# A change to a kernel

A Trainium2 kernel in raw Bass. Each change is traced through the code before it is run; then its result is given, and at the end why.

## The kernel

This version passes the check below. Parts that the changes do not touch are left out, as marked.

~~~python
import concourse.bass as bass
from concourse import mybir
from contextlib import ExitStack
def macaron_block_kernel(nc, x, ln_gamma, ln_beta, w_qkv, w_out, b_out, w_gate, w_up, w_down, out):
    fp32, fp32r, bf16, i32 = mybir.dt.float32, mybir.dt.float32r, mybir.dt.bfloat16, mybir.dt.int32
    ALU, ACT, AX = mybir.AluOpType, mybir.ActivationFunctionType, mybir.AxisListType
    P = 128
    BATCH, SEQ, D = x.shape
    assert D == P
    QT = SEQ // P
    INNER = w_out.shape[1]
    DH = 64
    HEADS = INNER // DH
    PAIRS = HEADS // 2
    HID = w_gate.shape[0]
    HJ = HID // P
    SCALE_INT8 = 1.0 / 127.0
# ... lines 18 to 20 left out
    WJ = 3 * HJ
    NPREP = 13
    POFF = [0, P, 3 * P, 6 * P]
    PCOLS = 10 * P
    TOFF = [P, 5 * P, 8 * P, 10 * P]
# ... lines 26 to 29 left out
    x_v = x.rearrange("b (t p) d -> p (b t) d", p=P)
    out_v = out.rearrange("b (t p) d -> p (b t) d", p=P)
    ctx = ExitStack()
    with ctx:
        def sb(name, shape, dt=fp32):
            return ctx.enter_context(nc.sbuf_tensor(name, shape, dt))
        def sem(name):
            return ctx.enter_context(nc.semaphore(name))
        ident = sb("ident", [P, P])
        ident_bf = sb("ident_bf", [P, P], bf16)
        mask_bf = sb("mask_bf", [P, 2 * P], bf16)
        zero_bf = sb("zero_bf", [P, SEQ], bf16)
        minus_half = sb("minus_half", [P, QT])
        gamma = sb("gamma", [P, 1])
        beta = sb("beta", [P, 1])
        bout = sb("bout", [P, 1])
        wqkv_sb = sb("wqkv_sb", [P, 3 * INNER // P, P])
        wo_sb = sb("wo_sb", [P, INNER])
        wffn_i = sb("wffn_i", [P, WJ * P], i32)
        wffn_f = sb("wffn_f", [P, WJ * P])
        wffn_hi = sb("wffn_hi", [P, WJ * P], fp32r)
        wffn_lo = sb("wffn_lo", [P, WJ * P], fp32r)
        woT = sb("woT", [P, INNER])
        m_hi = sb("m_hi", [P, HEADS * P], fp32r)
        m_lo = sb("m_lo", [P, HEADS * P], fp32r)
        n_hi = sb("n_hi", [P, HEADS * P], fp32r)
        n_lo = sb("n_lo", [P, HEADS * P], fp32r)
        xres = sb("xres", [P, BATCH * QT, D])
        xa_hi = sb("xa_hi", [P, BATCH * SEQ], fp32r)
        xa_lo = sb("xa_lo", [P, BATCH * SEQ], fp32r)
        KINDS = ("ffn", "outer", "inner")
        bnst = {k: sb(f"bnst_{k}", [P, QT, 6]) for k in KINDS}
# ... lines 62 to 69 stand in the diff
        silu_g = sb("silu_g", [P, 2, SEQ])
        h_f = sb("h_f", [P, 2, SEQ])
        h_hi = sb("h_hi", [P, HJ, SEQ], fp32r)
        h_lo = sb("h_lo", [P, HJ, SEQ], fp32r)
        yT = sb("yT", [P, SEQ])
        xa_f = sb("xa_f", [P, SEQ])
        m_st = sb("m_st", [P, 2, 2 * P], fp32r)
        xs = sb("xs", [P, 2, SEQ], fp32r)
        t_hi = [sb(f"t_hi{h}", [P, SEQ], fp32r) for h in range(2)]
        t_lo = [sb(f"t_lo{h}", [P, SEQ], fp32r) for h in range(2)]
        u_hi = sb("u_hi", [P, QT, 2, P], fp32r)
        u_lo = sb("u_lo", [P, QT, 2, P], fp32r)
        negm = [sb(f"negm{h}", [P, QT]) for h in range(2)]
        rsum = [sb(f"rsum{h}", [P, QT]) for h in range(2)]
        rrec = [sb(f"rrec{h}", [P, QT]) for h in range(2)]
        prob = [wqkv_sb[:, :, :].rearrange("p r d -> p (r d)")[:, h * PCOLS:(h + 1) * PCOLS] for h in range(2)]
        pt_hi = [sb(f"pt_hi{h}", [P, TCOLS], fp32r) for h in range(2)]
        pt_lo = [sb(f"pt_lo{h}", [P, TCOLS], fp32r) for h in range(2)]
        bank = [ctx.enter_context(nc.psum_tensor(f"bank{i}", [P, SEQ], fp32)) for i in range(8)]
        b_xT, b_g, b_u, b_d, b_back, b_xa = bank[0], bank[1:3], bank[3:5], bank[5], bank[6], bank[7]
        b_s01, b_s2, b_s3 = bank[0], bank[1], bank[2]
        b_t = [bank[3], bank[4]]
# ... lines 92 to 98 stand in the diff
        s_st = {k: sem(f"stats_{k}") for k in KINDS}
        s_mv = {k: sem(f"meanvar_{k}") for k in KINDS}
# ... lines 101 to 107 stand in the diff
        s_bk, s_x1 = sem("ffn_back"), sem("ffn_added")
        s_xaT, s_xaf, s_xah, s_xal = sem("xa_psum"), sem("xa_f"), sem("xa_hi"), sem("xa_lo")
        s_mst, s_xs = sem("m_staged"), sem("xs_staged")
        s_t, s_u, s_xhi, s_xlo = sem("t_done"), sem("u_done"), sem("tu_hi"), sem("tu_lo")
        s_s, s_max, s_exp, s_rc, s_nrm = sem("scores"), sem("maxima"), sem("exps"), sem("recips"), sem("probs")
        s_T, s_phi, s_plo, s_pv = sem("probsT"), sem("pt_hi"), sem("pt_lo"), sem("pv")
        s_y, s_yb, s_fin = sem("attn_yT"), sem("attn_back"), sem("attn_added")
        s_out = sem("stored")
        s_held = sem("held")
        def four_heads(t, i):
            return t[:, :].rearrange("p (g k h c) -> p g k h c", g=2, k=4, h=2)[:, i // 2, :, i % 2, :]
        def four(b):
            return b[:, :].rearrange("p (k c) -> p k c", k=4)
        def seq_slice(t, b):
            return t[:, bass.ds(b * SEQ, SEQ)]
        def tiles(b):
            return xres[:, bass.ds(b * QT, QT), :]
        def attention_loop(eng, pair):
            pair(0, 0, tail=False)
            with eng.Fori(0, BATCH - 1) as b:
                with eng.Fori(1, PAIRS) as j:
                    pair(b, b * PAIRS + j)
                pair(b + 1, b * PAIRS + PAIRS, done=b)
            with eng.Fori(1, PAIRS - 1) as j:
                pair(BATCH - 1, j + (BATCH - 1) * PAIRS)
            pair(BATCH - 1, BATCH * PAIRS - 1, nxt=False)
        def ffn_phase(step, eng, m0, tail_steps):
            attn = tail_steps is not None
            last = BATCH - 1
# ... lines 137 to 160 stand in the diff
                if not isinstance(n, int):
                    sp.wait_ge(s_t, 2 * n)
                sp.dma_start(m_st[:, 0, :].bitcast(fp32), m_hi[:, bass.ds(j * 2 * P, 2 * P)].bitcast(fp32)).then_inc(s_mst, 16)
                sp.dma_start(m_st[:, 1, :].bitcast(fp32), m_lo[:, bass.ds(j * 2 * P, 2 * P)].bitcast(fp32)).then_inc(s_mst, 16)
            def stage_x(b):
                if not isinstance(b, int):
                    sp.wait_ge(s_u, 2 * PAIRS * b)
                sp.dma_start(xs[:, 0, :].bitcast(fp32), seq_slice(xa_hi, b).bitcast(fp32)).then_inc(s_xs, 16)
                sp.dma_start(xs[:, 1, :].bitcast(fp32), seq_slice(xa_lo, b).bitcast(fp32)).then_inc(s_xs, 16)
            stage_m(0, 0)
            stage_x(0)
            with sp.Fori(1, PAIRS) as j:
                stage_m(j, j)
            with sp.Fori(1, BATCH) as b:
                stage_m(0, b * PAIRS)
                stage_x(b)
                with sp.Fori(1, PAIRS) as j:
                    stage_m(j, b * PAIRS + j)
            with sp.Fori(0, BATCH) as c:
                sp.wait_ge(s_x1, c + (BATCH + 1))
                sp.dma_start(out_v[:, bass.ds(c * QT, QT), :], tiles(c)).then_inc(s_out, 16)
            sp.wait_ge(s_out, 16 * BATCH)
        @block.gpsimd
        def _(pool):
            pool.memset(ident[:, :], 0.0).then_inc(s_ident, 1)
            pool.memset(mask_bf[:, :], 0.0).then_inc(s_mask, 1)
            pool.wait_ge(s_ident, 1)
            pool.affine_select(out=ident[:, :], in_=ident[:, :], compare_op=ALU.not_equal, fill=1.0,
                               base=0, pattern=[[-1, P]], channel_multiplier=1).then_inc(s_ident, 1)
            pool.wait_ge(s_mask, 1)
            pool.affine_select(out=mask_bf[:, :], in_=mask_bf[:, :], compare_op=ALU.is_ge, fill=MASKED,
                               base=0, pattern=[[-1, 2 * P]], channel_multiplier=1).then_inc(s_mask, 1)
            pool.wait_ge(s_ident, 2)
            pool.tensor_copy(ident_bf[:, :], ident[:, :]).then_inc(s_mask, 1)
            pool.memset(zero_bf[:, :], 0.0).then_inc(s_zero, 1)
            for h in range(2):
                pool.memset(pt_hi[h][:, 0:P].bitcast(fp32), 0.0).then_inc(s_zero, 1)
# ... lines 198 to 217 stand in the diff
                    cols = prob[h][:, POFF[q]:POFF[q] + P * (q + 1)]
                    pool.wait_ge(s_rc, 4 * k + (i + 1))
                    pool.sem_inc(s_held, 1)
                    pool.tensor_scalar(cols, cols, rrec[h][:, q:q + 1], 1.0, ALU.mult, ALU.mult).then_inc(s_nrm, 1)
# ... lines 222 to 260 stand in the diff
                    act.activation(four_heads(m_hi, i), four(bank[i + 3]), ACT.Copy, scale=SM_SCALE).then_inc(s_ph, 1)
                for i in range(2):
                    act.wait_ge(s_pp, i + 8)
                    act.activation(woT[:, i * SEQ:(i + 1) * SEQ], bank[i][:, :], ACT.Copy).then_inc(s_ph, 1)
            def prepare_n():
                for i in range(4):
# ... lines 267 to 272 stand in the diff
            ffn_phase(ffn_step, act, 0, (prepare_m_wo, prepare_n))
            def pt_split(h, k, groups):
                if groups[0] == 0 and (not isinstance(k, int) or k > 1):
                    act.wait_ge(s_pv, k - 1)
                for g in groups:
                    off, w = TGROUPS[g][0], P * len(TGROUPS[g][1])
                    act.wait_ge(s_T, 3 * k + (g + 1))
                    act.activation(pt_hi[h][:, off:off + w], b_t[g % 2][:, 0:w], ACT.Copy).then_inc(s_phi, 1)
            def softmax(h, k):
                if not isinstance(k, int) or k > 1:
                    act.wait_ge(s_T, 3 * k - 3)
                for i, q in enumerate((3, 2, 1, 0)):
                    sbank, off, _ = SBANK[q]
                    act.wait_ge(s_max, 3 * k + min(i + 1, 3))
                    act.activation(prob[h][:, POFF[q]:POFF[q] + P * (q + 1)], sbank[:, off:off + P * (q + 1)],
                                   ACT.Exp, bias=negm[h][:, q:q + 1], scale=1.0,
                                   accum_out=rsum[h][:, q:q + 1]).then_inc(s_exp, 1)
            def attn_y(b):
                act.wait_ge(s_pv, HEADS * (b + 1))
                act.activation(yT[:, :], b_y[:, :], ACT.Identity, bias=bout[:, :], scale=1.0).then_inc(s_y, 1)
            def scores_side(m):
                for h in range(2):
                    act.wait_ge(s_t, 2 * m + (h + 1))
# ... lines 296 to 301 stand in the diff
                softmax(0, 2 * n)
                if tail:
# ... lines 304 to 314 stand in the diff
                    scores_side(n + 1)
                pt_split(1, 2 * n + 1, (0, 1))
            scores_side(0)
            attention_loop(act, pair)
            pt_split(1, BATCH * HEADS - 1, (2,))
            attn_y(BATCH - 1)
            first_input(BATCH)
# ... lines 322 to 335 stand in the diff
                    last = dve.bn_stats(bnst[k][:, t, :], src(t))
                last.then_inc(s_st[k], 1)
                dve.wait_ge(s_st[k], i + 1)
                dve.sem_inc(s_held, 1)
                for t in range(QT):
# ... lines 341 to 355 stand in the diff
                return tiles(chunk).rearrange("p t d -> p (t d)")
            def input_lo(m):
                dve.wait_ge(s_xh, m + 1)
                dve.tensor_tensor(xT_lo[:, :], b_xT[:, :], xT_hi[:, :].bitcast(fp32), ALU.subtract).then_inc(s_xl, 1)
            def hidden(m, j):
                dve.wait_ge(s_silu, HJ * m + (j + 1))
                dve.wait_ge(s_up, HJ * m + (j + 1))
                dve.tensor_tensor(h_f[:, j % 2, :], silu_g[:, j % 2, :], b_u[j % 2][:, :], ALU.mult).then_inc(s_h, 1)
            def hidden_lo(m, j):
# ... lines 365 to 377 stand in the diff
                                             ALU.mult, ALU.add).then_inc(s_x1, 1)
                if cur:
                    hidden_lo(m, 0)
                if prev and attn:
                    dve.wait_ge(s_x1, c)
# ... lines 383 to 393 stand in the diff
                    input_lo(m + 1)
                if cur:
                    hidden_lo(m, 2)
                if prev2:
                    if not isinstance(c, int) or c > 2:
                        dve.wait_ge(s_xal, c - 2)
# ... lines 400 to 412 stand in the diff
                    dve.scalar_tensor_tensor(four_heads(m_lo, i), four(bank[i + 3]), SM_SCALE,
                                             four_heads(m_hi, i).bitcast(fp32), ALU.mult, ALU.subtract).then_inc(s_pl, 1)
            def prepare_n():
                for i in range(4):
# ... lines 417 to 426 stand in the diff
                    off, w = TGROUPS[g][0], P * len(TGROUPS[g][1])
                    dve.wait_ge(s_phi, 3 * k + (g + 1))
                    dve.tensor_tensor(pt_lo[h][:, off:off + w], b_t[g % 2][:, 0:w],
                                      pt_hi[h][:, off:off + w].bitcast(fp32), ALU.subtract).then_inc(s_plo, 1)
            def maxima(h, k, q):
                rows, i, src = {3: (slice(3, 4), 1, b_s3[:, :]), 2: (slice(2, 3), 2, b_s2[:, 0:3 * P]),
                                1: (slice(0, 2), 3, b_s01[:, :].rearrange("p (q k) -> p q k", q=2))}[q]
                dve.wait_ge(s_s, 3 * k + i)
                dve.tensor_reduce(negm[h][:, rows], src, axis=AX.X, op=ALU.max, negate=True).then_inc(s_max, 1)
# ... lines 436 to 447 stand in the diff
            def attn_add(b):
                dve.wait_ge(s_yb, b + 1)
                dve.tensor_tensor(tiles(b).rearrange("p t d -> p (t d)"), b_t[1][:, :],
                                  tiles(b).rearrange("p t d -> p (t d)"), ALU.add).then_inc(s_fin, 1)
            def scores_side(m):
                for h in range(2):
                    dve.wait_ge(s_xhi, 4 * m + (h + 1))
                    dve.tensor_tensor(t_lo[h][:, :], b_x[h][:, :], t_hi[h][:, :].bitcast(fp32),
# ... lines 456 to 469 stand in the diff
                    scores_side(n + 1)
                pt_split(1, 2 * n + 1, (0, 1))
# ... lines 472 to 482 stand in the diff
            def split_product(dst, lhs, rhs, start=True, stop=True):
                pe.matmul(dst, lhs[0], rhs[1], start=start, stop=False)
                pe.matmul(dst, lhs[1], rhs[0], start=False, stop=False)
                return pe.matmul(dst, lhs[0], rhs[0], start=False, stop=stop)
            pe.wait_ge(s_ident, 2)
# ... lines 488 to 497 stand in the diff
                return last
            def ffn_input(m):
                pe.wait_ge(s_xn["ffn"], m + 1)
                transpose4(b_xT, lambda t: xn["ffn"][:, t, :]).then_inc(s_xT, 1)
            def ffn_w(part, j):
                cols = slice((part * HJ + j) * P, (part * HJ + j + 1) * P)
                return wffn_hi[:, cols], wffn_lo[:, cols]
            def gate_up(m, j):
                if j >= 2:
                    pe.wait_ge(s_h, HJ * m + (j - 1))
                split_product(b_g[j % 2][:, :], ffn_w(0, j), (xT_hi[:, :], xT_lo[:, :])).then_inc(s_gate, 1)
                split_product(b_u[j % 2][:, :], ffn_w(1, j), (xT_hi[:, :], xT_lo[:, :])).then_inc(s_up, 1)
            def down(m, j):
                pe.wait_ge(s_hl, HJ * m + (j + 1))
                last = split_product(b_d[:, :], ffn_w(2, j), (h_hi[:, j, :], h_lo[:, j, :]),
# ... lines 513 to 519 stand in the diff
                if prev:
                    pe.wait_ge(s_yT, m)
                    transpose4(b_back, lambda t: yT[:, t * P:(t + 1) * P]).then_inc(s_bk, 1)
                if cur:
                    gate_up(m, 1)
                    gate_up(m, 2)
                if nxt:
                    ffn_input(m + 1)
                if cur:
                    down(m, 0)
                    down(m, 1)
                if prev2:
                    pe.wait_ge(s_xn["inner"], c - 1)
                    if not isinstance(c, int) or c > 2:
                        pe.wait_ge(s_xaf, c - 2)
                    transpose4(b_xa, lambda t: xn["inner"][:, t, :]).then_inc(s_xaT, 1)
                if cur:
                    down(m, 2)
            def head_rows(part, head):
                return wqkv_sb[DH * (head % 2):DH * (head % 2) + DH, part * PAIRS + head // 2, :]
            def heads_of(i):
# ... lines 541 to 547 stand in the diff
                                         start=True, stop=True)
                    last.then_inc(s_pp, 1)
                for i in range(2):
                    for k in range(4):
                        last = pe.transpose(bank[i][:, k * P:(k + 1) * P],
                                            wo_sb[:, (4 * i + k) * P:(4 * i + k + 1) * P], ident[:, :])
                    last.then_inc(s_pp, 1)
            def prepare_n():
                pe.wait_ge(s_ph, 9)
                for i in range(4):
                    pe.wait_ge(s_pl, i + 4)
                    for k, head in enumerate(heads_of(i)):
                        half = slice(DH * (head % 2), DH * (head % 2) + DH)
                        last = pe.matmul(bank[i + 3][:, k * P:(k + 1) * P], head_rows(2, head),
# ... lines 562 to 567 stand in the diff
            pe.wait_ge(s_mask, 3)
            pe.wait_ge(s_zero, 6)
            def transpose_probs(h, k, groups, done=None):
                for g in groups:
                    if g == 0:
                        pe.wait_ge(s_nrm, 4 * k + 4)
                        if not isinstance(k, int) or k > 0:
                            pe.wait_ge(s_plo, 3 * k)
                    if g == 1 and done is not None:
                        pe.wait_ge(s_fin, done + 1)
                    if g == 2:
                        pe.wait_ge(s_plo, 3 * k + 1)
                    blocks = TGROUPS[g][1]
                    for i, (kt, q) in enumerate(blocks):
                        last = pe.transpose(b_t[g % 2][:, i * P:(i + 1) * P],
                                            prob[h][:, POFF[q] + kt * P:POFF[q] + (kt + 1) * P], ident[:, :])
                    last.then_inc(s_T, 1)
            def scores(h, b, n, tiles_of):
                k = 2 * n + h
                pe.wait_ge(s_xlo, 4 * n + (h + 1))
                for q in tiles_of:
                    sbank, off, w = SBANK[q]
                    if q > 0 and (not isinstance(k, int) or k > 0):
                        pe.wait_ge(s_exp, 4 * k - 4 + {3: 1, 2: 2, 1: 4}[q])
                    keys = bass.ds(b * SEQ, w)
                    split_product(sbank[:, off:off + w], (t_hi[h][:, q * P:(q + 1) * P], t_lo[h][:, q * P:(q + 1) * P]),
                                  (xa_hi[:, keys], xa_lo[:, keys]), stop=False)
                    last = pe.matmul(sbank[:, off + q * P:off + w], ident_bf[:, :], mask_bf[:, 0:w - q * P],
                                     start=False, stop=True)
                    if q != 1:
                        last.then_inc(s_s, 1)
            def probs_values(h, k, n, first=False, last_of_seq=False, done=None):
                pe.wait_ge(s_plo, 3 * k + 3)
                if h == 0:
                    pe.wait_ge(s_xlo, 4 * n + 4)
                if first:
                    if done is not None:
                        pe.wait_ge(s_y, done + 1)
                    pe.matmul(b_y[:, :], zero_bf[:, 0:P], zero_bf[:, :], start=True, stop=False)
                for kt in range(QT):
                    if kt < QT - 1:
                        q0 = kt * P
                        cols = [pt[h][:, TOFF[kt]:TOFF[kt] + SEQ - q0] for pt in (pt_hi, pt_lo)]
                    else:
                        q0 = (QT - 2) * P
                        cols = [pt[h][:, :].rearrange("p (a c) -> p a c", c=P)[:, 0:TOFF[kt] // P + 1:TOFF[kt] // P, :]
                                for pt in (pt_hi, pt_lo)]
                    dst = b_y[:, q0:SEQ]
                    if kt == QT - 1:
                        dst = dst.rearrange("p (a c) -> p a c", c=P)
                    u = (u_hi[:, kt, h, :], u_lo[:, kt, h, :])
                    last = split_product(dst, u, cols, start=False, stop=False)
                if last_of_seq:
                    last = pe.matmul(b_y[:, :], zero_bf[:, 0:P], zero_bf[:, :], start=False, stop=True)
                last.then_inc(s_pv, 1)
            def values(b, n, cols):
                pe.wait_ge(s_xs, 32 * (b + 1))
                for i in range(2):
                    pe.wait_ge(s_xlo, 4 * n + (i + 1))
                    for kt in (2 * i, 2 * i + 1):
                        rows = slice(kt * P, (kt + 1) * P)
                        last = split_product(b_x[i][:, (kt % 2) * 2 * P:(kt % 2 + 1) * 2 * P],
                                             (xs[:, 0, rows], xs[:, 1, rows]), (n_hi[:, cols], n_lo[:, cols]))
                    last.then_inc(s_u, 1)
            def attn_back():
                transpose4(b_t[1], lambda t: yT[:, t * P:(t + 1) * P]).then_inc(s_yb, 1)
            def scores_side(b, m):
                pe.wait_ge(s_mst, 32 * (m + 1))
                for h in range(2):
                    if not isinstance(m, int) or m > 0:
                        pe.wait_ge(s_xlo, 4 * m - 1 + h)
                    cols = slice(h * P, (h + 1) * P)
                    split_product(b_x[h][:, :], (m_st[:, 0, cols], m_st[:, 1, cols]),
                                  (seq_slice(xa_hi, b), seq_slice(xa_lo, b))).then_inc(s_t, 1)
            def pair(b, n, tail=True, done=None, nxt=True):
                scores(0, b, n, (3, 2))
                if tail:
                    transpose_probs(1, 2 * n - 1, (2,))
                scores(0, b, n, (1, 0))
                values(b, n, bass.ds((n % PAIRS) * 2 * P, 2 * P))
                if tail:
                    probs_values(1, 2 * n - 1, n - 1, last_of_seq=done is not None)
                transpose_probs(0, 2 * n, (0, 1))
                scores(1, b, n, (3, 2))
                transpose_probs(0, 2 * n, (2,))
                scores(1, b, n, (1, 0))
                if done is not None:
                    pe.wait_ge(s_plo, 6 * n + 2)
                    pe.wait_ge(s_y, done + 1)
                    attn_back()
                if nxt:
                    scores_side((n + 1) // PAIRS, n + 1)
                probs_values(0, 2 * n, n, first=done is not None or not tail, done=done)
                transpose_probs(1, 2 * n + 1, (0, 1), done)
            scores_side(0, 0)
            attention_loop(pe, pair)
# ... lines 664 to 672 stand in the diff
def kernel(**inputs):
    import numpy as _np
    import concourse.bacc as _bacc
    from concourse import mybir as _mybir
    from concourse.bass_utils import run_bass_kernel_spmd as _run
    nc = _bacc.Bacc("TRN2", target_bir_lowering=False, num_devices=1)
    arrays, args = {}, []
    for name in _INS:
        a = _np.ascontiguousarray(inputs[name])
        arrays[f"in_{name}_dram"] = a
        args.append(nc.dram_tensor(f"in_{name}_dram", a.shape, _mybir.dt.from_np(a.dtype), kind="ExternalInput").ap())
    shape = arrays["in_L0_attn_x_dram"].shape
    args.append(nc.dram_tensor("out_0_dram", shape, _mybir.dt.float32, kind="ExternalOutput").ap())
    macaron_block_kernel(nc, *args)
    r = _run(nc, [arrays], core_ids=[0])
    return r.results[0]["out_0_dram"]
~~~

## The check

Each version is built for the chip and then run in the instruction-level simulator with its race detector on. The run must end, and the outputs must be finite and agree with the reference within bounds. A version can fail by a data race, a semaphore race, a deadlock, NaN or inf, wrong values, a read of memory that it has not written, or a refusal by the build. The simulator fills memory that was never written with NaN and refuses most reads of bytes that still belong to an earlier tile.

## Change 1, to the kernel above

~~~diff
--- before.py
+++ after.py
@@ -62,8 +62,8 @@
         bnmv = {k: sb(f"bnmv_{k}", [P, QT, 2]) for k in KINDS}
         vareps = {k: sb(f"vareps_{k}", [P, QT]) for k in KINDS}
         rstd = {k: sb(f"rstd_{k}", [P, QT]) for k in KINDS}
-        negmean = sb("negmean", [P, QT])
-        nmr = sb("nmr", [P, QT])
+        negmean = {k: sb(f"negmean_{k}", [P, QT]) for k in KINDS}
+        nmr = {k: sb(f"nmr_{k}", [P, QT]) for k in KINDS}
         xn = {k: sb(f"xn_{k}", [P, QT, D]) for k in KINDS}
         xT_hi = sb("xT_hi", [P, SEQ], fp32r)
         xT_lo = sb("xT_lo", [P, SEQ], fp32r)
@@ -92,7 +92,8 @@
         b_x = [bank[5], bank[6]]
         b_y = bank[7]
         SBANK = {3: (b_s3, 0, 4 * P), 2: (b_s2, 0, 3 * P), 1: (b_s01, 2 * P, 2 * P), 0: (b_s01, 0, 2 * P)}
-        s_ld_ffn, s_ld_x, s_ld_attn = sem("ld_ffn"), sem("ld_x"), sem("ld_attn")
+        s_ld_ffn, s_ld_x0, s_ld_x = sem("ld_ffn"), sem("ld_x0"), sem("ld_x")
+        s_ld_attn, s_ld_vec = sem("ld_attn"), sem("ld_vectors")
         s_ident, s_mask, s_zero = sem("ident_ready"), sem("mask_ready"), sem("zeros_ready")
         s_wf = sem("ffn_w_scaled")
         s_pp, s_ph, s_pl = sem("prep_product"), sem("prep_hi"), sem("prep_lo")
@@ -101,7 +102,7 @@
         s_ve = {k: sem(f"vareps_{k}") for k in KINDS}
         s_rs = {k: sem(f"rstd_{k}") for k in KINDS}
         s_xn = {k: sem(f"normed_{k}") for k in KINDS}
-        s_nmr = sem("minus_mean_rstd")
+        s_nmr = {k: sem(f"minus_mean_rstd_{k}") for k in KINDS}
         s_xT, s_xh, s_xl = sem("xT_psum"), sem("xT_hi"), sem("xT_lo")
         s_gate, s_up, s_silu, s_h = sem("gate"), sem("up"), sem("silu"), sem("h")
         s_hh, s_hl, s_dn, s_yT = sem("h_hi"), sem("h_lo"), sem("down"), sem("ffn_yT")
@@ -137,24 +138,25 @@
             step(0, m0, prev=False, prev2=False, attn=attn)
             if attn:
                 step(1, m0 + 1, prev2=False)
-            with eng.Fori(2 if attn else 1, last) as c:
+            with eng.Fori(2 if attn else 1, last - 1) as c:
                 step(c, c + m0, prev2=attn, attn=attn)
-            step(last, m0 + last, nxt=False, prev2=attn, attn=attn)
-            step(last + 1, m0 + last + 1, cur=False, nxt=False, prev2=attn, attn=attn)
+            step(last - 1, m0 + last - 1, nxt2=False, prev2=attn, attn=attn)
+            step(last, m0 + last, nxt=False, nxt2=False, prev2=attn, attn=attn)
+            step(last + 1, m0 + last + 1, cur=False, nxt=False, nxt2=False, prev2=attn, attn=attn)
             if attn:
                 tail_steps[0]()
-                step(last + 2, m0 + last + 2, cur=False, nxt=False, prev=False)
+                step(last + 2, m0 + last + 2, cur=False, nxt=False, nxt2=False, prev=False)
                 tail_steps[1]()
         block = ctx.enter_context(nc.Block())
         @block.sync
         def _(sp):
+            sp.dma_start(xres[:, 0:QT, :], x_v[:, 0:QT, :]).then_inc(s_ld_x0, 16)
             wi = wffn_i[:, :].rearrange("p (w d) -> p w d", d=P)
             sp.dma_start(wi[:, 0:HJ, :], w_gate.rearrange("(j p) d -> p j d", p=P)).then_inc(s_ld_ffn, 16)
-            sp.dma_start(wi[:, HJ:2 * HJ, :], w_up.rearrange("(j p) d -> p j d", p=P)).then_inc(s_ld_ffn, 16)
             sp.dma_start(wffn_i[:, 2 * HID:3 * HID], w_down).then_inc(s_ld_ffn, 16)
-            sp.dma_start(xres[:, :, :], x_v).then_inc(s_ld_x, 16)
+            sp.dma_start(xres[:, QT:, :], x_v[:, QT:, :]).then_inc(s_ld_x, 16)
+            sp.dma_start(wqkv_sb[:, :, :], w_qkv.rearrange("(r p) d -> p r d", p=P)).then_inc(s_ld_attn, 16)
             sp.dma_start(wo_sb[:, :], w_out).then_inc(s_ld_attn, 16)
-            sp.dma_start(wqkv_sb[:, :, :], w_qkv.rearrange("(r p) d -> p r d", p=P)).then_inc(s_ld_attn, 16)
             sp.wait_ge(s_pl, NPREP - 2)
             sp.wait_ge(s_xal, BATCH)
             def stage_m(j, n):
@@ -198,20 +200,26 @@
                 pool.memset(pt_lo[h][:, 0:P].bitcast(fp32), 0.0).then_inc(s_zero, 1)
             pool.memset(minus_half[:, :], -0.5).then_inc(s_zero, 1)
             pool.wait_ge(s_zero, 6)
-            def rsqrt(k, i):
+            def factors(k, i):
                 pool.wait_ge(s_ve[k], i + 1)
                 pool.tensor_tensor(rstd[k][:, :], vareps[k][:, :], minus_half[:, :], ALU.pow).then_inc(s_rs[k], 1)
-            rsqrt("ffn", 0)
-            def ffn_step(c, m, cur=True, nxt=True, prev=True, prev2=True, attn=True):
-                if nxt:
-                    rsqrt("ffn", m + 1)
+                pool.wait_ge(s_rs[k], i + 1)
+                pool.tensor_tensor(nmr[k][:, :], negmean[k][:, :], rstd[k][:, :], ALU.mult).then_inc(s_nmr[k], 1)
+            def ffn_step(c, m, cur=True, nxt=True, nxt2=True, prev=True, prev2=True, attn=True):
                 if prev and attn:
-                    rsqrt("outer", c - 1)
-                    rsqrt("inner", c - 1)
-                    pool.wait_ge(s_rs["inner"], c)
-                    pool.tensor_tensor(nmr[:, :], negmean[:, :], rstd["inner"][:, :], ALU.mult).then_inc(s_nmr, 1)
+                    factors("outer", c - 1)
+                if prev2:
+                    pool.wait_ge(s_xah, c - 1)
+                    pool.tensor_tensor(seq_slice(xa_lo, c - 2), xa_f[:, :], seq_slice(xa_hi, c - 2).bitcast(fp32),
+                                       ALU.subtract).then_inc(s_xal, 1)
+                if prev and attn:
+                    factors("inner", c - 1)
+                if nxt2:
+                    factors("ffn", m + 2)
             def nothing():
                 pass
+            factors("ffn", 0)
+            factors("ffn", 1)
             ffn_phase(ffn_step, pool, 0, (nothing, nothing))
             def normalise(h, k):
                 for i, q in enumerate((3, 2, 1, 0)):
@@ -222,39 +230,61 @@
             with pool.Fori(0, BATCH * PAIRS) as n:
                 for h in range(2):
                     normalise(h, 2 * n + h)
-            rsqrt("ffn", BATCH)
+            factors("ffn", BATCH)
+            factors("ffn", BATCH + 1)
             ffn_phase(ffn_step, pool, BATCH, None)
         @block.scalar
         def _(act):
-            act.dma_start(gamma[:, :], ln_gamma.rearrange("(p a) -> p a", a=1)).then_inc(s_ld_attn, 16)
-            act.dma_start(beta[:, :], ln_beta.rearrange("(p a) -> p a", a=1)).then_inc(s_ld_attn, 16)
-            act.dma_start(bout[:, :], b_out.rearrange("(p a) -> p a", a=1)).then_inc(s_ld_attn, 16)
+            wi = wffn_i[:, :].rearrange("p (w d) -> p w d", d=P)
+            act.dma_start(wi[:, HJ:2 * HJ, :], w_up.rearrange("(j p) d -> p j d", p=P)).then_inc(s_ld_ffn, 16)
+            act.dma_start(gamma[:, :], ln_gamma.rearrange("(p a) -> p a", a=1)).then_inc(s_ld_vec, 16)
+            act.dma_start(beta[:, :], ln_beta.rearrange("(p a) -> p a", a=1)).then_inc(s_ld_vec, 16)
+            act.dma_start(bout[:, :], b_out.rearrange("(p a) -> p a", a=1)).then_inc(s_ld_vec, 16)
             for i in range(3):
                 cols = slice(i * SEQ, min((i + 1) * SEQ, WJ * P))
                 act.wait_ge(s_pp, i + 1)
-                act.activation(wffn_hi[:, cols], bank[i][:, 0:cols.stop - cols.start], ACT.Copy).then_inc(s_ph, 1)
-            def ffn_step(c, m, cur=True, nxt=True, prev=True, prev2=True, attn=True):
-                if cur:
-                    for j in range(HJ):
-                        act.wait_ge(s_gate, HJ * m + (j + 1))
-                        act.activation(silu_g[:, j % 2, :], b_g[j % 2][:, :], ACT.Silu).then_inc(s_silu, 1)
-                        if j == HJ - 1 and nxt:
-                            act.wait_ge(s_xT, m + 2)
-                            act.activation(xT_hi[:, :], b_xT[:, :], ACT.Copy).then_inc(s_xh, 1)
-                        act.wait_ge(s_h, HJ * m + (j + 1))
-                        act.activation(h_hi[:, j, :], h_f[:, j % 2, :], ACT.Copy).then_inc(s_hh, 1)
+                act.activation(wffn_hi[:, cols], bank[i + 5][:, 0:cols.stop - cols.start], ACT.Copy).then_inc(s_ph, 1)
+            def tile_of(chunk):
+                return lambda t: xres[:, bass.ds(chunk * QT + t, 1), :].rearrange("p a d -> p (a d)")
+            def norm(k, i, src):
+                act.wait_ge(s_nmr[k], i + 1)
+                for t in range(QT):
+                    last = act.activation(xn[k][:, t, :], src(t), ACT.Identity, bias=nmr[k][:, t:t + 1],
+                                          scale=rstd[k][:, t:t + 1])
+                last.then_inc(s_xn[k], 1)
+            def ffn_step(c, m, cur=True, nxt=True, nxt2=True, prev=True, prev2=True, attn=True):
+                def hidden(j):
+                    act.wait_ge(s_gate, HJ * m + (j + 1))
+                    act.activation(silu_g[:, j % 2, :], b_g[j % 2][:, :], ACT.Silu).then_inc(s_silu, 1)
+                def hidden_hi(j):
+                    act.wait_ge(s_h, HJ * m + (j + 1))
+                    act.activation(h_hi[:, j, :], h_f[:, j % 2, :], ACT.Copy).then_inc(s_hh, 1)
+                if nxt:
+                    norm("ffn", m + 1, tile_of(c + 1))
+                if cur:
+                    hidden(0)
+                if prev2:
+                    norm("inner", c - 2, lambda t: xn["outer"][:, t, :])
+                if cur:
+                    hidden_hi(0)
+                    hidden(1)
+                    hidden_hi(1)
+                    hidden(2)
+                if nxt:
+                    act.wait_ge(s_xT, m + 2)
+                    act.activation(xT_hi[:, :], b_xT[:, :], ACT.Copy).then_inc(s_xh, 1)
+                if cur:
+                    hidden_hi(2)
+                if prev and attn:
+                    if not isinstance(c, int) or c > 1:
+                        act.wait_ge(s_xn["inner"], c - 1)
+                    norm("outer", c - 1, tile_of(c - 1))
                 if prev2:
                     act.wait_ge(s_xaf, c - 1)
                     act.activation(seq_slice(xa_hi, c - 2), xa_f[:, :], ACT.Copy).then_inc(s_xah, 1)
                 if cur:
                     act.wait_ge(s_dn, m + 1)
                     act.activation(yT[:, :], b_d[:, :], ACT.Copy).then_inc(s_yT, 1)
-                if prev and attn:
-                    act.wait_ge(s_nmr, c)
-                    for t in range(QT):
-                        last = act.activation(xn["inner"][:, t, :], xn["outer"][:, t, :], ACT.Identity,
-                                              bias=nmr[:, t:t + 1], scale=rstd["inner"][:, t:t + 1])
-                    last.then_inc(s_xn["inner"], 1)
             def prepare_m_wo():
                 for i in range(4):
                     act.wait_ge(s_pp, i + 4)
@@ -267,6 +297,7 @@
                     act.wait_ge(s_pp, i + 10)
                     act.activation(four_heads(n_hi, i), four(bank[i + 3]), ACT.Copy).then_inc(s_ph, 1)
             def first_input(m):
+                norm("ffn", m, tile_of(0))
                 act.wait_ge(s_xT, m + 1)
                 act.activation(xT_hi[:, :], b_xT[:, :], ACT.Copy).then_inc(s_xh, 1)
             first_input(0)
@@ -296,6 +327,10 @@
                     if not isinstance(m, int) or m > 0:
                         act.wait_ge(s_s, 6 * m - 3 + 3 * h)
                     act.activation(t_hi[h][:, :], b_x[h][:, :], ACT.Copy).then_inc(s_xhi, 1)
+            def values_hi(n, i):
+                act.wait_ge(s_u, 2 * n + (i + 1))
+                act.activation(u_hi[:, 2 * i:2 * i + 2, :, :].rearrange("p k h d -> p (k h d)"),
+                               b_x[i][:, :], ACT.Copy).then_inc(s_xhi, 1)
             def pair(b, n, tail=True, done=None, nxt=True):
                 if tail:
                     pt_split(1, 2 * n - 1, (2,))
@@ -304,11 +339,9 @@
                     act.wait_ge(s_pv, 2 * n)
                 if done is not None:
                     attn_y(done)
-                for i in range(2):
-                    act.wait_ge(s_u, 2 * n + (i + 1))
-                    act.activation(u_hi[:, 2 * i:2 * i + 2, :, :].rearrange("p k h d -> p (k h d)"),
-                                   b_x[i][:, :], ACT.Copy).then_inc(s_xhi, 1)
+                values_hi(n, 0)
                 pt_split(0, 2 * n, (0, 1))
+                values_hi(n, 1)
                 pt_split(0, 2 * n, (2,))
                 softmax(1, 2 * n + 1)
                 if nxt:
@@ -322,14 +355,6 @@
             ffn_phase(ffn_step, act, BATCH, None)
         @block.vector
         def _(dve):
-            dve.wait_ge(s_ld_ffn, 48)
-            dve.tensor_scalar(wffn_f[:, :], wffn_i[:, :], SCALE_INT8, None, ALU.mult).then_inc(s_wf, 1)
-            dve.wait_ge(s_ld_x, 16)
-            for i in range(3):
-                cols = slice(i * SEQ, min((i + 1) * SEQ, WJ * P))
-                dve.wait_ge(s_ph, i + 1)
-                dve.tensor_tensor(wffn_lo[:, cols], bank[i][:, 0:cols.stop - cols.start],
-                                  wffn_hi[:, cols].bitcast(fp32), ALU.subtract).then_inc(s_pl, 1)
             def stats(k, i, src):
                 dve.sem_inc(s_held, 1)
                 for t in range(QT):
@@ -341,15 +366,8 @@
                     last = dve.bn_aggr(bnmv[k][:, t, :], bnst[k][:, t, :])
                 last.then_inc(s_mv[k], 1)
                 dve.wait_ge(s_mv[k], i + 1)
-                if k == "inner":
-                    dve.tensor_scalar(negmean[:, :], bnmv[k][:, :, 0], -1.0, None, ALU.mult)
+                dve.tensor_scalar(negmean[k][:, :], bnmv[k][:, :, 0], -1.0, None, ALU.mult)
                 dve.tensor_scalar(vareps[k][:, :], bnmv[k][:, :, 1], EPS, None, ALU.add).then_inc(s_ve[k], 1)
-            def norm(k, i, src):
-                dve.wait_ge(s_rs[k], i + 1)
-                for t in range(QT):
-                    last = dve.tensor_scalar(xn[k][:, t, :], src(t), bnmv[k][:, t, 0:1], rstd[k][:, t:t + 1],
-                                             ALU.subtract, ALU.mult)
-                last.then_inc(s_xn[k], 1)
             def tile_of(chunk):
                 return lambda t: xres[:, bass.ds(chunk * QT + t, 1), :].rearrange("p a d -> p (a d)")
             def flat(chunk):
@@ -365,13 +383,9 @@
                 dve.wait_ge(s_hh, HJ * m + (j + 1))
                 dve.tensor_tensor(h_lo[:, j, :], h_f[:, j % 2, :], h_hi[:, j, :].bitcast(fp32),
                                   ALU.subtract).then_inc(s_hl, 1)
-            def ffn_step(c, m, cur=True, nxt=True, prev=True, prev2=True, attn=True):
-                if nxt:
-                    stats("ffn", m + 1, tile_of(c + 1))
+            def ffn_step(c, m, cur=True, nxt=True, nxt2=True, prev=True, prev2=True, attn=True):
                 if cur:
                     hidden(m, 0)
-                if nxt:
-                    norm("ffn", m + 1, tile_of(c + 1))
                 if prev:
                     dve.wait_ge(s_bk, m)
                     dve.scalar_tensor_tensor(flat(c - 1), b_back[:, :], 0.5, flat(c - 1),
@@ -383,11 +397,6 @@
                     stats("outer", c - 1, tile_of(c - 1))
                 if cur:
                     hidden(m, 1)
-                if prev and attn:
-                    if not isinstance(c, int) or c > 1:
-                        dve.wait_ge(s_xn["inner"], c - 1)
-                    norm("outer", c - 1, tile_of(c - 1))
-                if cur:
                     hidden_lo(m, 1)
                     hidden(m, 2)
                 if nxt:
@@ -400,13 +409,11 @@
                     dve.wait_ge(s_xaT, c - 1)
                     dve.tensor_scalar(xa_f[:, :], b_xa[:, :], gamma[:, :], beta[:, :],
                                       ALU.mult, ALU.add).then_inc(s_xaf, 1)
+                if nxt2:
+                    stats("ffn", m + 2, tile_of(c + 2))
                 if prev and attn:
                     dve.wait_ge(s_xn["outer"], c)
                     stats("inner", c - 1, lambda t: xn["outer"][:, t, :])
-                if prev2:
-                    dve.wait_ge(s_xah, c - 1)
-                    dve.tensor_tensor(seq_slice(xa_lo, c - 2), xa_f[:, :], seq_slice(xa_hi, c - 2).bitcast(fp32),
-                                      ALU.subtract).then_inc(s_xal, 1)
             def prepare_m():
                 for i in range(4):
                     dve.wait_ge(s_ph, i + 4)
@@ -417,10 +424,19 @@
                     dve.wait_ge(s_ph, i + 10)
                     dve.tensor_tensor(four_heads(n_lo, i), four(bank[i + 3]), four_heads(n_hi, i).bitcast(fp32),
                                       ALU.subtract).then_inc(s_pl, 1)
-            dve.wait_ge(s_ld_attn, 80)
+            dve.wait_ge(s_ld_x0, 16)
             stats("ffn", 0, tile_of(0))
-            norm("ffn", 0, tile_of(0))
+            dve.wait_ge(s_ld_ffn, 48)
+            dve.tensor_scalar(wffn_f[:, :], wffn_i[:, :], SCALE_INT8, None, ALU.mult).then_inc(s_wf, 1)
+            for i in range(3):
+                cols = slice(i * SEQ, min((i + 1) * SEQ, WJ * P))
+                dve.wait_ge(s_ph, i + 1)
+                dve.tensor_tensor(wffn_lo[:, cols], bank[i + 5][:, 0:cols.stop - cols.start],
+                                  wffn_hi[:, cols].bitcast(fp32), ALU.subtract).then_inc(s_pl, 1)
             input_lo(0)
+            dve.wait_ge(s_ld_x, 16)
+            dve.wait_ge(s_ld_vec, 48)
+            stats("ffn", 1, tile_of(1))
             ffn_phase(ffn_step, dve, 0, (prepare_m, prepare_n))
             def pt_split(h, k, groups):
                 for g in groups:
@@ -436,12 +452,20 @@
             def recip(h, k, q):
                 dve.wait_ge(s_exp, 4 * k + (4 - q))
                 dve.reciprocal(rrec[h][:, q:q + 1], rsum[h][:, q:q + 1]).then_inc(s_rc, 1)
-            def softmax(h, k, tail):
+            def values_lo(n, i):
+                rows = slice(2 * i, 2 * i + 2)
+                dve.wait_ge(s_xhi, 4 * n + (i + 3))
+                dve.tensor_tensor(u_lo[:, rows, :, :].rearrange("p k h d -> p (k h d)"), b_x[i][:, :],
+                                  u_hi[:, rows, :, :].rearrange("p k h d -> p (k h d)").bitcast(fp32),
+                                  ALU.subtract).then_inc(s_xlo, 1)
+            def softmax(h, k, tail, n=None):
                 maxima(h, k, 3)
                 maxima(h, k, 2)
                 if tail:
                     pt_split(1 - h, k - 1, (2,))
                 recip(h, k, 3)
+                if n is not None:
+                    values_lo(n, 1)
                 maxima(h, k, 1)
                 for q in (2, 1, 0):
                     recip(h, k, q)
@@ -456,14 +480,9 @@
                                       ALU.subtract).then_inc(s_xlo, 1)
             def pair(b, n, tail=True, done=None, nxt=True):
                 softmax(0, 2 * n, tail)
-                for i in range(2):
-                    rows = slice(2 * i, 2 * i + 2)
-                    dve.wait_ge(s_xhi, 4 * n + (i + 3))
-                    dve.tensor_tensor(u_lo[:, rows, :, :].rearrange("p k h d -> p (k h d)"), b_x[i][:, :],
-                                      u_hi[:, rows, :, :].rearrange("p k h d -> p (k h d)").bitcast(fp32),
-                                      ALU.subtract).then_inc(s_xlo, 1)
                 pt_split(0, 2 * n, (0, 1))
-                softmax(1, 2 * n + 1, True)
+                values_lo(n, 0)
+                softmax(1, 2 * n + 1, True, n)
                 if done is not None:
                     attn_add(done)
                 if nxt:
@@ -472,11 +491,12 @@
             scores_side(0)
             attention_loop(dve, pair)
             pt_split(1, BATCH * HEADS - 1, (2,))
+            dve.wait_ge(s_fin, BATCH - 1)
+            stats("ffn", BATCH, tile_of(0))
             attn_add(BATCH - 1)
             dve.wait_ge(s_fin, BATCH)
-            stats("ffn", BATCH, tile_of(0))
-            norm("ffn", BATCH, tile_of(0))
             input_lo(BATCH)
+            stats("ffn", BATCH + 1, tile_of(1))
             ffn_phase(ffn_step, dve, BATCH, None)
         @block.tensor
         def _(pe):
@@ -488,10 +508,9 @@
             pe.wait_ge(s_wf, 1)
             for i in range(3):
                 for k in range(4 * i, min(4 * i + 4, WJ)):
-                    last = pe.transpose(bank[i][:, (k - 4 * i) * P:(k - 4 * i + 1) * P],
+                    last = pe.transpose(bank[i + 5][:, (k - 4 * i) * P:(k - 4 * i + 1) * P],
                                         wffn_f[:, k * P:(k + 1) * P], ident[:, :])
                 last.then_inc(s_pp, 1)
-            pe.wait_ge(s_pl, 3)
             def transpose4(dst, src):
                 for t in range(QT):
                     last = pe.transpose(dst[:, t * P:(t + 1) * P], src(t), ident[:, :])
@@ -513,7 +532,7 @@
                                      start=j == 0, stop=j == HJ - 1)
                 if j == HJ - 1:
                     last.then_inc(s_dn, 1)
-            def ffn_step(c, m, cur=True, nxt=True, prev=True, prev2=True, attn=True):
+            def ffn_step(c, m, cur=True, nxt=True, nxt2=True, prev=True, prev2=True, attn=True):
                 if cur:
                     pe.wait_ge(s_xl, m + 1)
                     gate_up(m, 0)
@@ -541,7 +560,7 @@
                 return [8 * (i // 2) + 2 * k + i % 2 for k in range(4)]
             def prepare_m_wo():
                 pe.wait_ge(s_x1, BATCH)
-                pe.wait_ge(s_ld_attn, 80)
+                pe.wait_ge(s_ld_attn, 32)
                 for i in range(4):
                     for k, head in enumerate(heads_of(i)):
                         last = pe.matmul(bank[i + 3][:, k * P:(k + 1) * P], head_rows(0, head), head_rows(1, head),
@@ -562,6 +581,7 @@
                                          woT[half, (head // 2) * P:(head // 2 + 1) * P], start=True, stop=True)
                     last.then_inc(s_pp, 1)
             ffn_input(0)
+            pe.wait_ge(s_pl, 3)
             ffn_phase(ffn_step, pe, 0, (prepare_m_wo, prepare_n))
             pe.wait_ge(s_xal, BATCH)
             pe.wait_ge(s_pl, NPREP - 2)
@@ -664,9 +684,9 @@
             k = BATCH * HEADS - 1
             transpose_probs(1, k, (2,))
             probs_values(1, k, BATCH * PAIRS - 1, last_of_seq=True)
+            ffn_input(BATCH)
             pe.wait_ge(s_y, BATCH)
             attn_back()
-            ffn_input(BATCH)
             ffn_phase(ffn_step, pe, BATCH, None)
 _INS = ['L0_attn_x', 'L0_attn_ln_gamma', 'L0_attn_ln_beta', 'L0_attn_w_qkv', 'L0_attn_w_out', 'L0_attn_b_out',
         'L0_ffn_w_gate', 'L0_ffn_w_up', 'L0_ffn_w_down']
~~~

### Trace

1. The hunks in order.
   - `negmean` and `nmr` become one per kind.
   - `s_ld_x0` and `s_ld_vec` are new, and `s_nmr` becomes a dict.
   - `ffn_phase` peels `last - 1` and passes `nxt2`.
   - SP's loads are reordered. `w_up` moves to ACT, and chunk 0 of `xres` loads first.
   - Pool: `factors` computes rstd and nmr, and Pool now writes `xa_lo`.
   - ACT: all three norms move here, weight preparation reads `bank[i + 5]`, and `values_hi` is split around `pt_split`.
   - DVE: norms and `xa_lo` leave, `stats("ffn")` runs two chunks ahead, and `values_lo` is split.
   - PE: weight transposes go to banks 5 to 7, `pe.wait_ge(s_pl, 3)` moves after `ffn_input(0)`, and the last `ffn_input(BATCH)` precedes `attn_back`.

2. Loads. `s_ld_ffn` gets 3 x 16 = 48 from two queues, and its printed wait is for 48, the whole total. `s_ld_attn` now gets 32, and PE waits 32. `s_ld_vec` gets 48, and DVE waits 48. The Trainium skill's DMA page says only the full count means landed; every printed wait is for a full total. ACT reads chunk 0 only after `s_nmr["ffn"]`, which follows DVE's `s_ld_x0` wait. `bout` reaches ACT through DVE's `s_ld_vec` wait and later chains.

3. Startup. PE transposes weights into banks 5, 6, 7. ACT copies hi after `s_pp`, and DVE subtracts after `s_ph`. `ffn_input(0)` writes bank 0, which the startup weight preparation no longer uses. The first user of `wffn_lo` is `gate_up`, after `s_pl` 3; bank 5 is next written by `down`, later still. Does the order block? DVE: stats 0, weights, `input_lo(0)`. ACT: three copies, norm 0, `xT_hi`. Pool: ffn 0, then ffn 1, whose stats follow `input_lo(0)`. No cycle.

4. Order of factors. Phase 1: DVE issues ffn0, ffn1, step 0: ffn2, step 1: outer0, ffn3, inner0. Pool issues ffn0, ffn1, ffn2, outer0, inner0, ffn3. The swap of ffn3 and inner0 is harmless if DVE does not need Pool's ffn3 for inner0: it needs `s_xn["outer"]` >= 1, from ACT's norm outer(0), fed by Pool's outer0. Closed.

5. Middle step c. Could a cycle hide here?
   - ACT starts with norm ffn m+1, needing Pool's end of step c-1, which needs DVE's stats inner(c-2) of step c-1, which needs ACT's norm outer of step c-1. All are earlier.
   - ACT norm inner(c-2) needs Pool's inner factor of step c-1.
   - PE then transposes to `b_xa`, DVE forms `xa_f`, ACT `xa_hi`, Pool `xa_lo`.
   - ACT's norm outer(c-1) precedes its `s_xaf` wait, and Pool's outer factor precedes its `s_xah` wait.
   The chain is acyclic.

6. Overwrites of statistics. `negmean["ffn"]` for m+2 is written after `input_lo(m+1)`, whose chain `s_xh` <- `s_xT` <- `s_xn` <- `s_nmr` >= m+2 shows that Pool finished factors m+1 and ACT its norm. That also protects `rstd` and `nmr`. Outer: DVE's earlier `dve.wait_ge(s_xn["outer"], c)` covers the previous chunk. Inner: `dve.wait_ge(s_xaT, c - 1)` stands before stats inner(c-1) and follows ACT's norm inner(c-2). `negmean` carries no increment, but the `vareps` op behind it on DVE does; the skill describes VectorE's queue as strict FIFO.

7. `xn` and `xa`. ACT rewrites `xn["outer"]` after `s_xn["inner"]` >= c-1, and DVE's read is covered through `s_nmr["inner"]`. `xn["inner"]` is rewritten after the previous step's `s_xaf` wait, hence after PE's transposes. `xn["ffn"]` is rewritten after ACT's own earlier `s_xT` wait. For `xa_f`, c=3 waits `s_xal` >= 1, that is Pool's xa_lo(0), which itself follows `s_xah`. Pool's subtract reads SBUF only, so the PSUM ban is not met. Its fp32r output on Pool is a form DVE used before; the Trainium skill does not say whether Pool may write it.

8. ACT's FFN buffers. `silu_g[0]` for j=2 follows `hidden_hi(0)`, which waited `s_h`. `h_hi` for m follows the previous step's `s_dn`. `xT_hi` follows `s_xT` m+2, queued on PE behind `gate_up(m, 2)`. DVE's in-place `xres` add on chunk c-1 follows `s_bk`, far behind ACT's norm of that chunk.

9. Tail of phase 1, c = BATCH, then BATCH+1. Pool at last+1: outer(last), xa_lo(last-1), inner(last). At last+2, `prev=False` leaves only xa_lo(last), waiting `s_xah` >= BATCH. ACT at last+2 norms inner(last) with `s_nmr["inner"]` >= BATCH, available. PE's preparation between them uses banks 0, 1, 3 to 6, not `b_xa`. `s_xal` reaches BATCH, as SP and PE require. `nxt2` stops at c = last-2, so chunk c+2 <= last. The static step 1 asks for chunk 3, so BATCH must be at least 4; its value is not printed.

10. Attention. `s_xhi` and `s_xlo` per pair: 4n+1, 4n+2 from `scores_side`, then 4n+3 and 4n+4 from values, order kept. ACT: values 0, `pt_split` (0,1), values 1, `pt_split` (2,), `softmax(1)`. DVE: `pt_split` (0,1), values_lo 0, maxima 3 and 2, `pt_split` (2,), recip 3, values_lo 1, maxima 1. Does PE need 4n+4 before something DVE awaits ahead of values_lo 1? PE's `scores(1, ...)` needs only 4n+2, and `transpose_probs(0, 2 * n, (2,))` needs `s_plo` 6n+1. PE's `scores_side` waits 4n+3 and 4n+4 later, after `scores(1, b, n, (1, 0))`. recip 3 needs ACT's first exp, which needs `s_max` 6n+4, already given. No cycle. `u_hi` overwrites follow `s_pv` >= 2n; `u_lo` inherits that through `s_xhi`. Bank 5 is reused after 4n+3 and bank 6 after 4n+4. For `done`, `attn_back` still waits `s_plo` 6n+2.

11. Entry to phase 2. Bank 0 was scores; PE's last `transpose_probs` group 0 waited all four probabilities, so exps and maxima are finished. DVE's stats of tile 0 need `attn_add(0)`, covered by `s_fin` >= BATCH-1. `tile_of(1)` follows `s_fin` >= BATCH. Bank 4 is read by `attn_add` before `input_lo(BATCH)`, and `gate_up` waits `s_xl`. ACT does `attn_y` before `first_input`, so PE's `s_y` wait is met.

12. Growth is four [P, QT] fp32 tensors, a few dozen bytes a partition, and four semaphores. No fault was found. The riskiest new access is Pool's read of `xa_f` while DVE rewrites it; `dve.wait_ge(s_xal, c - 2)` closes it. What remains is Pool's fp32r output and the unseen BATCH. The forecast is a pass.

Verdict before the run: it passes the check (chance of passing: 85 in 100).

### Result

The version passed the check.

## Why change 1 passed

A near version failed with a data race:

~~~text
RaceCondition: Single-core race (core 0)
WRITE(negmean_ffn) without proper synchronization with prior op READ(negmean_ffn) which is Pool instruction #586, but this WRITE is only synchronized with Pool instructions through #584.
Prior Instruction I-329 :  PL TensorTensor wait:S[rstd_ffn]>=9 out=[dt.float32@nmr_ffn_set:[[4, 128], [1, 4]]] in=[dt.float32@negmean_ffn_set:[[4, 128], [1, 4]], dt.float32@rstd_ffn_set:[[4, 128], [1, 4]]] op=AluOpType.mult  update:S[minus_mean_rstd_ffn]++1
[cut]
~~~

From that version to this one:

~~~diff
--- before.py
+++ after.py
@@ -494,8 +494,8 @@
             dve.wait_ge(s_fin, BATCH - 1)
             stats("ffn", BATCH, tile_of(0))
-            stats("ffn", BATCH + 1, tile_of(1))
             attn_add(BATCH - 1)
             dve.wait_ge(s_fin, BATCH)
             input_lo(BATCH)
+            stats("ffn", BATCH + 1, tile_of(1))
             ffn_phase(ffn_step, dve, BATCH, None)
         @block.tensor
~~~

At the entry to phase 2, `factors("ffn", BATCH)` on Pool reads `negmean["ffn"]`, and `stats("ffn", BATCH + 1, tile_of(1))` on DVE rewrites that buffer.

`input_lo(BATCH)` stands between them. Its `dve.wait_ge(s_xh, m + 1)` asks for BATCH + 1. ACT gives that count in `first_input(BATCH)`, after `norm("ffn", m, tile_of(0))` has waited on `s_nmr["ffn"]`. Pool increments `s_nmr` on the very multiply that reads `negmean`. So DVE's write follows Pool's read, and it also follows ACT's reads of `rstd` and `nmr` (through PE's `s_xn` wait and ACT's `s_xT` wait).

The near version issued the second stats before `attn_add(BATCH - 1)` and `input_lo(BATCH)`. The waits left ahead of it, such as `s_fin` (incremented by DVE) and `s_st` and `s_mv` (DVE again), say nothing of that Pool multiply; the message has DVE synchronised with Pool only through #584, and the read is #586. The message names the pair: a write of `negmean_ffn` against I-329, which waits for `rstd_ffn` at 9. That fits `i + 1` with `i` = BATCH = 8, the instruction being likely the multiply of `factors("ffn", BATCH)`.

The rule comes from the message and the code: one buffer per kind, so the next write must follow a wait that proves the last reader done. The overview page agrees that engines synchronise only through semaphores.

The trace in hindsight. Step 6 decided it: the chain `s_xh` <- `s_xT` <- `s_xn` <- `s_nmr` behind `input_lo(m+1)`, which for m + 1 = BATCH is the protection the near version lost. Step 11 walked the entry to phase 2 without naming `negmean`, and step 12 ranked Pool's read of `xa_f` as the riskiest access; the near run shows another place that really breaks.

Step 1 is false in one detail: it says that all three norms move to ACT, but the inner norm was already on ACT before the change, and only the ffn and outer norms move there from DVE.

The run settles, for build and simulator only, Pool's fp32r output of step 7. It also settles that BATCH meets step 9's need of at least 4; the message's 9 suggests 8. Step 7 had left the fp32r point open. How `vareps` covers `negmean` in step 6 rests on in-order DVE completion, which the pass does not prove for a chip.

To carry over. When statistics are issued further ahead into a buffer that holds one chunk per kind, check at each phase entry, not only in the loop, that a wait before the next write proves the other engine's last read done.
